# A change to a kernel

A Trainium2 kernel in raw Bass for eight cores. Each change is traced through the code before it is run; then its result is given, and at the end why.

## The inputs

From the reference program:

~~~python
kernel_name = 'mk_macaron_d1_jaxref_r8_66164c'
_drawn_inputs = setup_inputs
def setup_inputs(seed: int=0):
    np.random.seed(seed)
    _w = jnp.asarray
    def _L0_attn_setup():
        import jax, jax.numpy as jnp
        import numpy as np
        B, S, E, H, D = (1, 256, 128, 16, 64)
        LAM_INIT = 0.8
        LN_EPS = 1e-05
        key = jax.random.key(seed)
        ks = jax.random.split(key, 6)
        w = 0.02
        return {'X': jax.random.normal(ks[0], (B, S, E), dtype=jnp.float32), 'Wq': jax.random.normal(ks[1], (H, E, 2 * D), dtype=jnp.float32) * w, 'bq': jnp.zeros((H, 2 * D), dtype=jnp.float32), 'Wk': jax.random.normal(ks[2], (H, E, 2 * D), dtype=jnp.float32) * w, 'bk': jnp.zeros((H, 2 * D), dtype=jnp.float32), 'Wv': jax.random.normal(ks[3], (H, E, D), dtype=jnp.float32) * w, 'bv': jnp.zeros((H, D), dtype=jnp.float32), 'Wo': jax.random.normal(ks[4], (H * D, E), dtype=jnp.float32) * w, 'bo': jnp.zeros((E,), dtype=jnp.float32), 'gamma': jnp.ones((E,), dtype=jnp.float32), 'beta': jnp.zeros((E,), dtype=jnp.float32), 'lam': jnp.float32(0.5)}
    _L0_attn_in = _L0_attn_setup()
    def _L0_ffn_setup():
        import jax, jax.numpy as jnp
        import numpy as np
        NUM_EXPERTS = 8
        HIDDEN = 128
        FFN = 512
        BATCH = 2
        SEQ = 256
        key = jax.random.key(seed)
        k_x, k_g, k_u, k_d = jax.random.split(key, 4)
        scale_in = 1.0 / np.sqrt(HIDDEN)
        scale_mid = 1.0 / np.sqrt(FFN)
        return {'hidden_states': jax.random.normal(k_x, (BATCH, SEQ, HIDDEN), dtype=jnp.float32), 'Wg': jax.random.normal(k_g, (NUM_EXPERTS, HIDDEN, FFN), dtype=jnp.float32) * scale_in, 'Wu': jax.random.normal(k_u, (NUM_EXPERTS, HIDDEN, FFN), dtype=jnp.float32) * scale_in, 'Wd': jax.random.normal(k_d, (NUM_EXPERTS, FFN, HIDDEN), dtype=jnp.float32) * scale_mid}
    _L0_ffn_in = _L0_ffn_setup()
    _d = {'L0_attn_X': _L0_attn_in['X'], 'L0_attn_Wq': _L0_attn_in['Wq'], 'L0_attn_bq': _L0_attn_in['bq'], 'L0_attn_Wk': _L0_attn_in['Wk'], 'L0_attn_bk': _L0_attn_in['bk'], 'L0_attn_Wv': _L0_attn_in['Wv'], 'L0_attn_bv': _L0_attn_in['bv'], 'L0_attn_Wo': _L0_attn_in['Wo'], 'L0_attn_bo': _L0_attn_in['bo'], 'L0_attn_gamma': _L0_attn_in['gamma'], 'L0_attn_beta': _L0_attn_in['beta'], 'L0_attn_lam': _L0_attn_in['lam'], 'L0_ffn_Wg': _L0_ffn_in['Wg'], 'L0_ffn_Wu': _L0_ffn_in['Wu'], 'L0_ffn_Wd': _L0_ffn_in['Wd']}
    _x0 = _d['L0_attn_X']
    _d['L0_attn_X'] = jax.random.normal(jax.random.fold_in(jax.random.key(seed), 1), (8, 512, 128), dtype=_x0.dtype)
    del _x0
    return _d
def setup_inputs(seed=0):
    import zlib
    import numpy as np
    out = dict(_drawn_inputs(seed))
    spreads = {'L0_attn_bq': (0.0, 0.8),
     'L0_attn_bk': (0.0, 2.0),
     'L0_attn_bv': (0.0, 0.672),
     'L0_attn_bo': (0.0, 0.27),
     'L0_attn_gamma': (1.0, 0.577),
     'L0_attn_beta': (0.0, 0.605)}
    factors = {'L0_attn_Wq': 8.0, 'L0_attn_Wk': 8.0, 'L0_attn_Wv': 7.524}
    for name, (base, spread) in spreads.items():
        noise = np.random.default_rng([zlib.crc32(name.encode()), seed]).standard_normal(out[name].shape)
        drawn = base * np.exp(spread * noise) if base else spread * noise
        out[name] = jnp.asarray(drawn.astype(out[name].dtype))
    for name, factor in factors.items():
        out[name] = (out[name] * factor).astype(out[name].dtype)
    return out
~~~

## The kernel

This version passes the check below. Parts that the changes do not touch are left out, as marked.

~~~python
from contextlib import ExitStack
import concourse.bass as bass
from concourse import mybir
F32 = mybir.dt.float32
F32R = mybir.dt.float32r
ALU = mybir.AluOpType
ACT = mybir.ActivationFunctionType
AX_X = mybir.AxisListType.X
P = 128
CORES = 8
LN_EPS = 1e-5
FFN_SCALE = 0.5
ATTN_SCALE = 1.0 - 0.8
DMA = 16
def f32(ap):
    return ap.bitcast(F32)
def three_pass(nc, out, w_hi, w_lo, m_hi, m_lo, start, stop, low_ready=None, same_group=False):
    nc.tensor.matmul(out, w_hi, m_hi, start=start, stop=False, skip_group_check=same_group)
    nc.tensor.matmul(out, w_lo, m_hi, start=False, stop=False, skip_group_check=same_group)
    if low_ready is not None:
        nc.tensor.wait_ge(*low_ready)
    return nc.tensor.matmul(out, w_hi, m_lo, start=False, stop=stop, skip_group_check=same_group)
def wait(engine, semaphore, count):
    if count > 0:
        engine.wait_ge(semaphore, count)
class Memory:
    def __init__(self, nc, ctx):
        self.nc, self.ctx = nc, ctx
    def sb(self, name, shape, dt=F32):
        return self.ctx.enter_context(self.nc.sbuf_tensor(name, shape, dt))
    def ps(self, name, shape):
        return self.ctx.enter_context(self.nc.psum_tensor(name, shape, F32))
    def sem(self, name):
        return self.ctx.enter_context(self.nc.semaphore(name))
# ... lines 35 to 37 left out
def program(nc, m, ctx, X, Wq, bq, Wk, bk, Wv, bv, Wo, bo, gamma, beta, lam, Wg, Wu, Wd, out):
    NE, E, F = Wg.shape
    S = X.shape[1]
    J = S // P
    H, _, D2 = Wq.shape
    D = Wv.shape[2]
# ... lines 44 to 46 left out
    PAIRS = H // 2
    QT = J
    SLOTS = H * QT
# ... lines 50 to 53 left out
    KB, HB = 3, 4
    E1, E2 = 5, 4
    HALF_SLOTS = 4
    HALVES = 2
    HALF = J // HALVES
    HS = HALF * P
# ... lines 60 to 64 left out
    turn_T, y = m.sb("turn_T", [P, S]), m.sb("y", [P, J, E])
# ... lines 66 to 69 left out
    wqk_hi, wqk_lo = m.sb("wqk_hi", [P, H, 2 * P], F32R), m.sb("wqk_lo", [P, H, 2 * P], F32R)
    wv_hi, wv_lo = m.sb("wv_hi", [P, H, D], F32R), m.sb("wv_lo", [P, H, D], F32R)
    wo_hi, wo_lo = m.sb("wo_hi", [P, PAIRS, E], F32R), m.sb("wo_lo", [P, PAIRS, E], F32R)
    bq_s, bk_s, bo_s = m.sb("bq_s", [P, H]), m.sb("bk_s", [P, H]), m.sb("bo_s", [P, 1])
    bv_s = m.sb("bv_s", [P, PAIRS])
    BIAS_ROWS = 2 * H + PAIRS + 1
    bias_rows = m.sb("bias_rows", [BIAS_ROWS, P])
    raw_lam, minus_lam, one_minus_lam = m.sb("raw_lam", [P, 1]), m.sb("minus_lam", [P, 1]), m.sb("one_minus_lam", [P, 1])
    gamma_b, beta_b = m.sb("gamma_b", [P, 1, E]), m.sb("beta_b", [P, 1, E])
# ... lines 79 to 85 stand in the diff
    QK, V, O = H * 2 * P, H * D, PAIRS * E
# ... lines 87 to 93 stand in the diff
    psA = [m.ps(f"psA{i}", [P, 2, S]) for i in range(2)]
    psT, psO, psY, psM = m.ps("psT", [P, J, P]), m.ps("psO", [P, S]), m.ps("psY", [P, S]), m.ps("psM", [P, S])
    psG, psU = [psA[0][:, n] for n in range(2)], [psA[1][:, n] for n in range(2)]
    psD = psY
    psH = [psM[:, 0:HS], psO[:, 0:HS]]
    tiles = [slice(half * HALF, (half + 1) * HALF) for half in range(HALVES)]
    cols = [slice(half * HS, (half + 1) * HS) for half in range(HALVES)]
    ident_done, out_done = m.sem("ident_done"), m.sem("out_done")
    x_in = [m.sem(f"x_in{half}") for half in range(HALVES)]
    loaded = [m.sem(f"loaded{s}") for s in range(RING)]
    first_in = [[m.sem(f"first_in{u}_{k}") for k in range(3)] for u in range(RING)]
    w_hi_done, w_first, w_split, w_hi_dve = m.sem("w_hi_done"), m.sem("w_first"), m.sem("w_split"), m.sem("w_hi_dve")
    in_bias, in_rows, rows_turned = m.sem("in_bias"), m.sem("in_rows"), m.sem("rows_turned")
    a_hi_done, a_lo_done, bias_done = m.sem("a_hi_done"), m.sem("a_lo_done"), m.sem("bias_done")
    stats_done, mean_done, var_done, rstd_done = m.sem("stats_done"), m.sem("mean_done"), m.sem("var_done"), m.sem("rstd_done")
    z_done, zT_done, z_hi_done, z_lo_done = m.sem("z_done"), m.sem("zT_done"), m.sem("z_hi_done"), m.sem("z_lo_done")
    g_done, u_done, d_done = m.sem("g_done"), m.sem("u_done"), m.sem("d_done")
    gate_done, hid_done, h_hi_done, h_lo_done = m.sem("gate_done"), m.sem("hid_done"), m.sem("h_hi_done"), m.sem("h_lo_done")
    dT_copied, dT_back, x_done = m.sem("dT_copied"), m.sem("dT_back"), m.sem("x_done")
# ... lines 113 to 120 stand in the diff
        m.sem(n) for n in ("y_T_done", "y_turned", "y_scaled", "residual_done", "x2_done"))
    NORMS = [("z", 0, 0), ("z", 0, 1), ("z", 1, 0), ("z", 1, 1), ("y", 0, 0), ("y", 0, 1), ("z", 2, 0), ("z", 2, 1)]
    X_v, out_v = X[0].rearrange("(p j) e -> p j e", j=J), out[0].rearrange("(p j) e -> p j e", j=J)
    A_PIECES = [(kind, 4 * n, 4 * n + 4) for n in range(H // 4) for kind in "qk"]
    A_PIECES += [("v", 0, H // 2), ("v", H // 2, H), ("o", 0, PAIRS // 2), ("o", PAIRS // 2, PAIRS)]
    A_STEP = {FC * (2 + n // 2) + 1 + n % 2: piece for n, piece in enumerate(A_PIECES)}
    a_in = [m.sem(f"a_in{n}") for n in range(len(A_PIECES))]
# ... lines 128 to 130 left out
    def piece_of(piece):
        kind, first, end = piece
        at = slice(first, end)
# ... lines 134 to 137 left out
        cols = slice(0, P) if kind == "q" else slice(P, 2 * P)
# ... lines 139 to 145 left out
        u = NE * f + e + 1
        return (u, (0, 1, None, 2)[r]) if c < NC and r != 2 and e > 0 and u < PASSES * NE and (f, c) != (0, NC - 1) else None
    def loads(u):
        return 3 * DMA * (u // RING)
    def lo_count(u):
        return 3 * u
# ... lines 152 to 164 stand in the diff
        return m_filled, M_ORDER.index(use) + 1
    def read(use):
        if use[0] == "v":
            on = on_vector(use)
            return (v_read_dve if on else v_read_act), sum(on_vector(("v", k)) == on for k in range(use[1] + 1))
        return m_read, M_HEADS.index(use) + 1
# ... lines 171 to 225 stand in the diff
        def load_use(u):
            s = u % RING
            if u == RING:
                sp.wait_ge(w_first, 3)
            elif u > RING:
                sp.wait_ge(w_split, lo_count(u - RING))
            landed = first_in[u] if u < RING else [loaded[s]] * 3
            sp.dma_start(raw[0][:, s], Wg[u % NE]).then_inc(landed[0], DMA)
            sp.dma_start(raw[1][:, s], Wu[u % NE]).then_inc(landed[1], DMA)
            sp.dma_start(raw[2][:, s].rearrange("p (c n) -> p c n", c=FC),
                         Wd[u % NE].rearrange("(c p) n -> p c n", p=P)).then_inc(landed[2], DMA)
        def load_piece(n):
            kind, first, end = A_PIECES[n]
            at = slice(first, end)
            if kind == "v":
                sp.dma_start(raw_v[:, at], Wv[at].rearrange("h e d -> e h d")).then_inc(a_in[n], DMA)
            elif kind == "o":
                sp.dma_start(raw_o[:, at], Wo.rearrange("(g p) e -> p g e", p=P)[:, at]).then_inc(a_in[n], DMA)
            elif kind == "q":
                sp.dma_start(raw_qk[:, at, 0:P], Wq[at].rearrange("h e c -> e h c")).then_inc(a_in[n], DMA)
            else:
                sp.dma_start(raw_qk[:, at, P:2 * P], Wk[at].rearrange("h e c -> e h c")).then_inc(a_in[n], DMA)
        def load_rows():
            sp.dma_start(bias_rows[0:H], bq).then_inc(in_rows, DMA)
            sp.dma_start(bias_rows[H:2 * H], bk).then_inc(in_rows, DMA)
            sp.dma_start(bias_rows[2 * H:2 * H + PAIRS], bv.rearrange("(g n) d -> g (n d)", n=2)).then_inc(in_rows, DMA)
            sp.dma_start(bias_rows[2 * H + PAIRS:BIAS_ROWS], bo.rearrange("(a e) -> a e", a=1)).then_inc(in_rows, DMA)
        def load_biases():
            with nc.allow_non_contiguous_dma("one value for all partitions, once"):
                sp.dma_start(gamma_b[:, 0], gamma.rearrange("(a e) -> a e", a=1).to_broadcast([P, E])).then_inc(in_bias, DMA)
                sp.dma_start(beta_b[:, 0], beta.rearrange("(a e) -> a e", a=1).to_broadcast([P, E])).then_inc(in_bias, DMA)
                sp.dma_start(raw_lam[:], lam.rearrange("(a b) -> a b", a=1).to_broadcast([P, 1])).then_inc(in_bias, DMA)
        def load_x(half):
            sp.dma_start(x_a[:, tiles[half]], X_v[:, tiles[half]]).then_inc(x_in[half], DMA)
# ... lines 260 to 263 left out
        load_rows()
        for u in range(2, NE + RING):
            load_use(u)
            for n in (2 * u - 4, 2 * u - 3):
                if n < len(A_PIECES):
# ... lines 269 to 274 stand in the diff
            sp.wait_ge(x_done, HALVES + half + 1)
            sp.dma_start(out_v[:, tiles[half]], x_b[:, tiles[half]]).then_inc(out_done, DMA)
        sp.wait_ge(out_done, HALVES * DMA)
    @block.gpsimd
    def _(pool):
        def norm_scale(norm):
            n, at = NORMS.index(norm), tiles[norm[2]]
            pool.wait_ge(var_done, n + 1)
            nc.gpsimd.tensor_tensor(rstd[:, at], var_eps[:, at], minus_half[:, at], ALU.pow).then_inc(rstd_done, 1)
        def split_low(u, k):
            if u == LATE_U:
                pool.wait_ge(w_hi_dve, k + 1)
            else:
                pool.wait_ge(w_hi_done, 3 * (u if u < LATE_U else u - 1) + k + 1)
            nc.gpsimd.tensor_tensor(w_lo[k][:, u % RING], raw[k][:, u % RING], f32(w_hi[k][:, u % RING]),
                                    ALU.subtract).then_inc(w_split, 1)
        def split_attention(n, piece):
# ... lines 292 to 295 left out
            nc.gpsimd.tensor_tensor(lo, source, f32(hi), ALU.subtract).then_inc(a_lo_done, 1)
        def feed_forward(f):
            for c in range(NC):
                if (due := split_due(f, c)) is not None:
                    split_low(*due)
# ... lines 301 to 315 stand in the diff
        pool.wait_ge(ident_done, 2)
        nc.gpsimd.affine_select(out=ident[:], in_=ident[:], compare_op=ALU.not_equal, fill=1.0, base=0,
                                pattern=[[-1, P]], channel_multiplier=1).then_inc(ident_done, 1)
        pool.wait_ge(ident_done, 3)
        for norm in NORMS[0:2]:
            norm_scale(norm)
        for k in range(3):
            split_low(1, k)
# ... lines 324 to 336 stand in the diff
    @block.vector
    def _(dve):
        def norm_stats(norm, part):
            n, at = NORMS.index(norm), tiles[norm[2]]
            if norm[0:2] == ("z", 1):
                dve.wait_ge(x_done, norm[2] + 1)
            if norm[0:2] == ("z", 0):
                dve.wait_ge(x_in[norm[2]], DMA)
# ... lines 345 to 352 left out
            nc.vector.tensor_scalar(var_eps[:, at], mv[:, at, 1], LN_EPS, None, ALU.add).then_inc(var_done, 1)
        def norm_z(norm, part):
            dve.wait_ge(rstd_done, NORMS.index(norm) + 1)
# ... lines 356 to 384 left out
        def low_h(g):
            dve.wait_ge(h_hi_done, g + 1)
            nc.vector.tensor_tensor(h_lo[g % NH], hid[:, g % 2], f32(h_hi[g % NH]), ALU.subtract).then_inc(h_lo_done, 1)
        def feed_forward(f, x_from, x_to):
            for c in range(NC + 1):
# ... lines 390 to 397 left out
                if f == 0 and c - 1 in A_STEP and A_STEP[c - 1][0] == "q":
                    split_q(A_PIECES.index(A_STEP[c - 1]), A_STEP[c - 1])
            for half in range(HALVES):
                at = tiles[half]
                dve.wait_ge(dT_back, HALVES * f + half + 1)
                nc.vector.scalar_tensor_tensor(x_to[:, at], psH[half].rearrange("p (j e) -> p j e", e=E), FFN_SCALE, x_from[:, at],
                                               ALU.mult, ALU.add).then_inc(x_done, 1)
        def low_m(use, psM_=psM[:]):
            kind, k = use
# ... lines 407 to 442 stand in the diff
        def output_stats(half):
            dve.wait_ge(y_turned, half + 1)
            norm_stats(("y", 0, half), turned_y)
        def scale_output(half):
            for j in range(J)[tiles[half]]:
                last = nc.vector.scalar_tensor_tensor(y[:, j], turned_y(j), mv[:, j, 0:1], gamma_b[:, 0], ALU.subtract, ALU.mult)
            last.then_inc(y_scaled, 1)
        def output(half):
            dve.wait_ge(rstd_done, NORMS.index(("y", 0, half)) + 1)
            dve.wait_ge(y_scaled, half + 1)
            for j in range(J)[tiles[half]]:
                last = nc.vector.scalar_tensor_tensor(x_a[:, j], y[:, j], rstd[:, j:j + 1], x_a[:, j], ALU.mult, ALU.add)
            last.then_inc(x2_done, 1)
        def attention():
            for half in range(HALVES):
# ... lines 458 to 486 stand in the diff
                                           ALU.mult, ALU.add).then_inc(residual_done, 1)
            low_last_o(0)
            low_last_o(1)
            dve.wait_ge(residual_done, 1)
            output_stats(0)
# ... lines 492 to 509 left out
        for half in range(HALVES):
            norm_stats(("z", 0, half), lambda j: x_a[:, j])
        for half in range(HALVES):
# ... lines 513 to 522 left out
    def _(act):
# ... lines 524 to 546 left out
        def feed_forward(f):
# ... lines 548 to 560 left out
            for half in range(HALVES):
                nc.scalar.activation(turn_T[:, cols[half]], psD[:, cols[half]], ACT.Copy).then_inc(dT_copied, 1)
            if f == 0:
                split_high(NE, 2)
        def high_m(use, psM_=psM[:]):
            kind, k = use
            act.wait_ge(*filled(use))
# ... lines 568 to 577 stand in the diff
                act.wait_ge(*mixed(i - E2))
            for n, e in enumerate((e1[:, i % E1], e2[:, i % E2])):
                act.wait_ge(max_done, 2 * i + n + 1)
                nc.scalar.activation(e, psA[i % 2][:, n], ACT.Exp, bias=neg_max[:, i % E1, n:n + 1],
                                     accum_out=sums[:, i % E1, n:n + 1]).then_inc(exp_done, 1)
        def copy_p(i):
            h, qt = ORDER[i]
            wait(act, pv_done, (h - HB) // 2 + 1)
# ... lines 586 to 621 stand in the diff
        high_z(0, 0)
        split_high(0, 0)
        high_z(0, 1)
        split_high(0, 1)
        feed_forward(0)
        nc.scalar.activation(act_warm[:], ident[:, 0:1], ACT.Exp)
        for half in range(HALVES):
            high_z(1, half)
        attention()
        for half in range(HALVES):
# ... lines 632 to 634 left out
    def _(pe):
# ... lines 636 to 693 left out
        def turn_back(half):
            for j in range(HALF):
                last = nc.tensor.matmul(psH[half][:, j * P:(j + 1) * P], turn_T[:, half * HS + j * P:half * HS + (j + 1) * P], ident[:],
                                        start=True, stop=True, is_transpose=True)
            return last
        def fill_m(use, psM_=psM[:], low_ready=None):
            kind, k = use
            if kind == "v":
                half, st = divmod(k, J)
                at, heads = slice(st * P, (st + 1) * P), slice(half * HV, (half + 1) * HV)
                last = three_pass(nc, psM_, z_hi[:, at], z_lo[:, at], wv_hi[:, heads].rearrange("p h d -> p (h d)"),
                                  wv_lo[:, heads].rearrange("p h d -> p (h d)"), True, True)
            else:
                at = slice(0, P) if kind == "q" else slice(P, 2 * P)
                last = three_pass(nc, psM_, wqk_hi[:, k, at], wqk_lo[:, k, at], z_hi[:], z_lo[:], True, True, low_ready)
            last.then_inc(m_filled, 1)
        def score(i):
            h, qt = ORDER[i]
            at, n = slice(qt * P, (qt + 1) * P), h % KB
            if qt == 0:
                pe.wait_ge(m_hi, max(M_HEADS.index(("k", h)), M_HEADS.index(("q", h))) + 1)
            if i == 1:
                pe.wait_ge(*read(FIRST[2]))
            wait(pe, exp_done, 2 * (i - 1))
            for step, (q, k) in enumerate(((q_hi, k_hi), (q_hi, k_lo), (q_lo, k_hi))):
                if qt == 0 and step > 0:
                    pe.wait_ge(*read(("k" if step == 1 else "q", h)))
                for softmax, rows in enumerate((slice(0, D), slice(D, P))):
                    last = nc.tensor.matmul(psA[i % 2][:, softmax], q[rows, n, at], k[rows, n], start=step == 0, stop=step == 2)
                    if step == 2:
                        last.then_inc(scores, 1)
        def wait_copied(slots):
            by_vector = sum(copied_by_vector(s) for s in range(slots))
            wait(pe, copied_dve, by_vector)
            wait(pe, copied_act, slots - by_vector)
        def transpose_p(i):
# ... lines 730 to 743 stand in the diff
                last = nc.tensor.matmul(psO[head * D:(head + 1) * D], v_sb[:, kt, h], probs_kq[:, h % HB, kt],
                                        start=(kt == 0), stop=(kt == J - 1))
# ... lines 746 to 755 stand in the diff
                    h = 2 * LAST + head
                    last = nc.tensor.matmul(psH[half][head * D:(head + 1) * D], v_sb[:, kt, h], probs_kq[:, h % HB, kt, cols[half]],
                                            start=(kt == 0), stop=(kt == J - 1))
            last.then_inc(pv_done, 1)
        def project_last(half):
# ... lines 761 to 771 stand in the diff
            pe.wait_ge(z_hi_done, 2 * HALVES)
# ... lines 773 to 798 stand in the diff
        transpose_z(1)
        attention()
        transpose_z(2)
        feed_forward(1, 2)
_INS = ["L0_attn_X", "L0_attn_Wq", "L0_attn_bq", "L0_attn_Wk", "L0_attn_bk", "L0_attn_Wv", "L0_attn_bv", "L0_attn_Wo",
# ... lines 804 to 823 left out
~~~

## The check

Each version is built for the chip and then run in the instruction-level simulator with its race detector on. The run must end, and the outputs must be finite and agree with the reference within bounds. A version can fail by a data race, a semaphore race, a deadlock, NaN or inf, wrong values, a read of memory that it has not written, or a refusal by the build. The simulator fills memory that was never written with NaN and refuses most reads of bytes that still belong to an earlier tile. The race detector takes semaphore waits and drains, with what follows from them, as order. Queue order serves between TensorE's matmuls and transposes, except in the row-tile case below; on another engine it does not order a compute instruction's write after an earlier compute instruction's read, whatever the distance. It also counts as data races, when nothing orders them, two engines on one PSUM bank and 32-partition quadrant, reads included; two matmuls from different row tiles of one tiling mode into one bank and quadrant; and two Pool instructions in which different Q7 cores both read or both write the same 16 partitions, the cores being counted from each operand's start partition. A wait on an engine's compute instruction covers its earlier compute instructions. Most reads of SBUF or PSUM bytes last written under another tensor's name are refused, padding included.

## Change 1, to the kernel above

~~~diff
--- before.py
+++ after.py
@@ -79,7 +79,8 @@
     q_hi, q_lo = m.sb("q_hi", [P, KB, S], F32R), m.sb("q_lo", [P, KB, S], F32R)
     k_hi, k_lo = m.sb("k_hi", [P, KB, S], F32R), m.sb("k_lo", [P, KB, S], F32R)
     v_sb = m.sb("v_sb", [P, J, H, D])
-    neg_max, sums, recips = m.sb("neg_max", [P, E1, 2]), m.sb("sums", [P, E1, 2]), m.sb("recips", [P, E1, 2])
+    neg_max, sums = m.sb("neg_max", [P, E1, 2]), m.sb("sums", [P, E1, 2])
+    recips, ratio = m.sb("recips", [P, SLOTS, 2]), m.sb("ratio", [P, E1])
     e1, e2 = m.sb("e1", [P, E1, S]), m.sb("e2", [P, E2, S])
     room = m.sb("room", [P, HB * J * S])
     probs_kq = room[:].rearrange("p (n k q) -> p n k q", n=HB, k=J)
@@ -87,7 +88,9 @@
     raw_qk = room[:, 0:QK].rearrange("p (h c) -> p h c", h=H)
     raw_v = room[:, QK:QK + V].rearrange("p (h d) -> p h d", h=H)
     raw_o = room[:, QK + V:QK + V + O].rearrange("p (g e) -> p g e", e=E)
-    o_hi, o_lo = m.sb("o_hi", [P, S], F32R), m.sb("o_lo", [P, S], F32R)
+    o_raw, o_scale = m.sb("o_raw", [P, S]), m.sb("o_scale", [P, S])
+    scale_rows = nc.dram_tensor("scale_rows", (PAIRS, 2, S), F32, kind="Internal").ap()
+    o_hi, o_lo = ([w[:, 2 * g:2 * g + 2].rearrange("p h c -> p (h c)") for g in range(PAIRS)] for w in (wqk_hi, wqk_lo))
     gate, hid = e1[:, 0:2], e1[:, 2:4]
     held = [t[:, n] for t in (k_hi, k_lo, q_hi, q_lo) for n in range(KB)]
     h_hi, h_lo = held[0:NH], held[NH:2 * NH]
@@ -113,8 +116,8 @@
     m_filled, m_hi, m_read = m.sem("m_filled"), m.sem("m_hi"), m.sem("m_read")
     v_read_act, v_read_dve = m.sem("v_read_act"), m.sem("v_read_dve")
     scores, max_done, exp_done, recip_done = m.sem("scores"), m.sem("max_done"), m.sem("exp_done"), m.sem("recip_done")
-    e1_scaled, e2_dve, e2_pool, probs_dve, probs_pool = (
-        m.sem(n) for n in ("e1_scaled", "e2_dve", "e2_pool", "probs_dve", "probs_pool"))
+    ratio_done, rows_out, rows_in, o_raw_done = m.sem("ratio_done"), m.sem("rows_out"), m.sem("rows_in"), m.sem("o_raw_done")
+    e2_scaled, probs_dve, probs_pool = m.sem("e2_scaled"), m.sem("probs_dve"), m.sem("probs_pool")
     probs_T, copied_act, copied_dve = m.sem("probs_T"), m.sem("copied_act"), m.sem("copied_dve")
     pv_done, o_hi_done, o_lo_done, wo_done = m.sem("pv_done"), m.sem("o_hi_done"), m.sem("o_lo_done"), m.sem("wo_done")
     y_T_done, y_turned, y_scaled, residual_done, x2_done = (
@@ -152,13 +155,17 @@
     FIRST = [("k", 0), ("q", 0), ("k", 1), ("q", 1)]
     FIRST_BANK = [psT[:].rearrange("p k q -> p (k q)"), psO[:], psA[1][:, 0], psM[:]]
     HV = H // 2
-    M_AT = {2 * n + 1: ("v", n) for n in range(2 * J)}
-    for h in range(H - 2):
-        early = {H - 4: (0, 1), H - 3: (-1, 0)}.get(h, (0, 2))
-        M_AT[h * QT + early[0]] = ("k", h + 2)
-        M_AT[h * QT + early[1]] = ("q", h + 2)
-    M_ORDER = FIRST + [M_AT[i] for i in sorted(M_AT)]
-    M_HEADS = [use for use in M_ORDER if use[0] != "v"]
+    TURNS = SLOTS // 2
+    M_AT = {}
+    for h in range(H - 4):
+        M_AT[2 * h], M_AT[2 * h + 1] = ("k", h + 2), ("q", h + 2)
+    M_AT |= {2 * H - 8: ("k", H - 2), 2 * H - 7: ("q", H - 2), 2 * H - 6: ("k", H - 1), 2 * H - 5: ("q", H - 1)}
+    V_EARLY = [(("v", 0), psY), (("v", 1), psT)]
+    V_AT = {n: ("v", n + 2) for n in range(2 * J - 2)}
+    M_HEADS = FIRST + [M_AT[t] for t in sorted(M_AT)]
+    M_ORDER = FIRST + [use for use, _ in V_EARLY]
+    for t in range(TURNS):
+        M_ORDER += [at[t] for at in (M_AT, V_AT) if t in at]
     def v_of(bank):
         return bank.rearrange("p (h d) -> p h d", d=D)
     def filled(use):
@@ -171,55 +178,44 @@
     V_ON_DVE = (1, 3, 5, 7)
     def on_vector(use):
         return use[1] in V_ON_DVE
-    MIX, MIX_V, TURN, COPY, M_READ = 1, 3, 4, 5, 1
-    WEIGH = [(13, 13), (15, 13), (17, 14), (19, 14)]
-    O_HIGH, O_LOW, O_PROJECT = (20, 15), (21, 16), (22, 17)
+    TURN, COPY = 1, 2
+    WEIGH = [(6, 6), (7, 6), (8, 7), (9, 7)]
+    O_RAW, O_HIGH, O_LOW = (10, 8), (11, 8), (11, 8)
+    PROJECT = {30: 0, 31: 3}
     LAST = PAIRS - 1
     ORDER = [(h, qt) for h in range(2 * LAST) for qt in range(QT)] + [(2 * LAST + n, qt) for half in tiles for n in range(2) for qt in range(QT)[half]]
-    TURNED_LAST, COPIED_LAST = SLOTS + 1, SLOTS + 2
-    HALF_AT = (COPIED_LAST, COPIED_LAST + 1)
-    LAST_O_HIGH, LAST_PROJECT, LAST_Y, LAST_TURN = 1, 2, 3, 3
-    SPARE_T = SLOTS - HALF_SLOTS
-    ATTN_STEPS = HALF_AT[1] + LAST_TURN + 1
-    DVE_STEPS = COPIED_LAST + 1
+    HALF_ODD = SLOTS - 2 * QT
+    SPARE_T = SLOTS - HALF_SLOTS + 1
     LATE_U = NE + 1
-    LATE_STEP = {20: 0, 24: 1, 28: 2}
-    LAST_SPLIT = 10
-    def slot_due(i, lag):
-        return i - lag if 0 <= i - lag < SLOTS else None
-    def turned_at(i):
-        return [s for s in range(SLOTS) if min(s + TURN, TURNED_LAST) == i]
-    def copied_at(i):
-        return [s for s in range(SLOTS) if min(s + COPY, COPIED_LAST) == i]
-    def pair_due(i, lags):
+    LATE_TURN = {10: 0, 12: 1, 14: 2}
+    LAST_SPLIT = 5
+    def pair_due(t, lags):
         for g in range(LAST):
-            if i == 2 * QT * g + lags[g == LAST - 1]:
+            if t == QT * g + lags[g == LAST - 1]:
                 return g
         return None
     def bank_t(i):
         if i >= SPARE_T:
             n, bank = divmod(i - SPARE_T, 2)
             return psA[n][:, bank].rearrange("p (k q) -> p k q", q=P)
-        return psT[:]
-    def half_due(i, lag):
-        return HALF_AT.index(i - lag) if i - lag in HALF_AT else None
-    SCALED_V, SCALED_LESS, MIXED_V = (0, 2), (2,), (3,)
-    COPIED_V = (SLOTS - 3, SLOTS - 1)
-    def scaled_by_vector(i):
-        return i == SLOTS - 1 or i % QT in SCALED_V and i % (2 * QT) not in SCALED_LESS
+        if i % 2 == 0:
+            return psT[:]
+        return (psY if i < HALF_ODD else psM)[:].rearrange("p (k q) -> p k q", q=P)
+    MIXED_V = (5,)
+    COPIED_V = (3,)
+    def whole(i):
+        return i >= 2 * QT * LAST
+    def mixed_by_vector(i):
+        return whole(i) or i % 8 in MIXED_V
+    def scaled_by_pool(i):
+        return whole(i) or not mixed_by_vector(i)
     def copied_by_vector(i):
-        return i in COPIED_V
-    def mixed_by_vector(i):
-        return i % QT in MIXED_V
+        return not whole(i) and i % 4 in COPIED_V
     def count(which, i):
-        return sum(s % QT in which for s in range(i + 1))
-    def pool_mixed(i):
-        return i + 1 - count(MIXED_V, i)
-    def e2_scaled(i):
-        by_vector = sum(scaled_by_vector(s) for s in range(i + 1))
-        return (e2_dve, by_vector) if scaled_by_vector(i) else (e2_pool, i + 1 - by_vector)
+        return sum(which(s) for s in range(i + 1))
     def mixed(i):
-        return (probs_dve, count(MIXED_V, i)) if mixed_by_vector(i) else (probs_pool, pool_mixed(i))
+        by_vector = count(mixed_by_vector, i)
+        return (probs_dve, by_vector) if mixed_by_vector(i) else (probs_pool, i + 1 - by_vector)
     block = ctx.enter_context(nc.Block())
     @block.sync
     def _(sp):
@@ -269,6 +265,17 @@
                     load_piece(n)
             if u == 3:
                 load_biases()
+        for g in range(LAST):
+            slots = slice(2 * QT * g, 2 * QT * (g + 1))
+            sp.wait_ge(ratio_done, 2 * QT * (g + 1))
+            with nc.allow_non_contiguous_dma("one value for each row of a score tile"):
+                for n in range(2):
+                    sp.dma_start(scale_rows[g, n].rearrange("(t p) -> p t", p=P),
+                                 recips[:, 2 * QT * g + QT * n:2 * QT * g + QT * (n + 1), 0]).then_inc(rows_out, DMA)
+            sp.wait_ge(rows_out, 2 * DMA * (g + 1))
+            wait(sp, o_raw_done, g)
+            for n in range(2):
+                sp.dma_start(o_scale[n * D:(n + 1) * D], scale_rows[g, n].rearrange("(a q) -> a q", a=1).to_broadcast([D, S])).then_inc(rows_in, DMA)
         for u in range(NE + RING, PASSES * NE):
             load_use(u)
         for half in range(HALVES):
@@ -301,15 +308,15 @@
                 if f == 0 and c - 1 in A_STEP and A_STEP[c - 1][0] != "q":
                     split_attention(A_PIECES.index(A_STEP[c - 1]), A_STEP[c - 1])
         def mix(i):
-            r1, r2 = recips[:, i % E1, 0:1], recips[:, i % E1, 1:2]
-            pool.wait_ge(recip_done, i + 1)
-            if not mixed_by_vector(i):
-                nc.gpsimd.tensor_scalar(e1[:, i % E1], e1[:, i % E1], r1, 1.0, ALU.mult, ALU.mult).then_inc(e1_scaled, 1)
-            if not scaled_by_vector(i):
-                nc.gpsimd.tensor_scalar(e2[:, i % E2], e2[:, i % E2], r2, minus_lam[:], ALU.mult, ALU.mult).then_inc(e2_pool, 1)
-            if not mixed_by_vector(i):
-                pool.wait_ge(e1_scaled, pool_mixed(i))
-                pool.wait_ge(*e2_scaled(i))
+            if not scaled_by_pool(i):
+                return
+            if whole(i):
+                pool.wait_ge(recip_done, i + 1)
+                nc.gpsimd.tensor_scalar(e2[:, i % E2], e2[:, i % E2], recips[:, i, 1:2], minus_lam[:], ALU.mult, ALU.mult).then_inc(e2_scaled, 1)
+            else:
+                pool.wait_ge(ratio_done, i + 1)
+                nc.gpsimd.tensor_scalar(e2[:, i % E2], e2[:, i % E2], ratio[:, i % E1:i % E1 + 1], 1.0, ALU.mult, ALU.mult).then_inc(e2_scaled, 1)
+                pool.wait_ge(e2_scaled, count(scaled_by_pool, i))
                 nc.gpsimd.tensor_tensor(e1[:, i % E1], e1[:, i % E1], e2[:, i % E2], ALU.add).then_inc(probs_pool, 1)
         nc.gpsimd.memset(ident[:], 0.0).then_inc(ident_done, 1)
         nc.gpsimd.memset(minus_half[:], -0.5).then_inc(ident_done, 1)
@@ -324,13 +331,13 @@
         feed_forward(0)
         for norm in NORMS[2:4]:
             norm_scale(norm)
-        for i in range(SLOTS + MIX):
-            if (past := slot_due(i, MIX)) is not None:
-                mix(past)
-            if i == LAST_SPLIT:
+        for t in range(TURNS):
+            mix(2 * t)
+            mix(2 * t + 1)
+            if t == LAST_SPLIT:
                 split_low(NE, 2)
-            if i in LATE_STEP:
-                split_low(LATE_U, LATE_STEP[i])
+            if t in LATE_TURN:
+                split_low(LATE_U, LATE_TURN[t])
         for norm in NORMS[4:]:
             norm_scale(norm)
         feed_forward(1)
@@ -407,36 +414,46 @@
             dve.wait_ge(m_hi, M_HEADS.index(use) + 1)
             hi, lo, bias = (q_hi, q_lo, bq_s) if kind == "q" else (k_hi, k_lo, bk_s)
             nc.vector.scalar_tensor_tensor(lo[:, k % KB], psM_, bias[:, k:k + 1], f32(hi[:, k % KB]), ALU.add, ALU.subtract).then_inc(m_read, 1)
-        def copy_v(use):
+        def copy_v(use, bank=psO):
             half, st = divmod(use[1], J)
             dve.wait_ge(*filled(use))
-            nc.vector.tensor_copy(v_sb[:, st, half * HV:(half + 1) * HV], v_of(psM[:])).then_inc(v_read_dve, 1)
+            nc.vector.tensor_copy(v_sb[:, st, half * HV:(half + 1) * HV], v_of(bank[:].rearrange("p k q -> p (k q)") if bank is psT else bank[:])).then_inc(v_read_dve, 1)
         def maximum(i):
             for n in range(2):
                 dve.wait_ge(scores, 2 * i + n + 1)
                 nc.vector.tensor_reduce(neg_max[:, i % E1, n:n + 1], psA[i % 2][:, n], axis=AX_X, op=ALU.max, negate=True).then_inc(max_done, 1)
         def reciprocals(i):
             dve.wait_ge(exp_done, 2 * i + 2)
-            nc.vector.reciprocal(recips[:, i % E1], sums[:, i % E1]).then_inc(recip_done, 1)
-            if scaled_by_vector(i):
+            nc.vector.reciprocal(recips[:, i], sums[:, i % E1]).then_inc(recip_done, 1)
+            if not whole(i):
                 dve.wait_ge(recip_done, i + 1)
-                nc.vector.tensor_scalar(e2[:, i % E2], e2[:, i % E2], recips[:, i % E1, 1:2], minus_lam[:],
-                                        ALU.mult, ALU.mult).then_inc(e2_dve, 1)
+                nc.vector.tensor_scalar(ratio[:, i % E1:i % E1 + 1], sums[:, i % E1, 0:1], recips[:, i, 1:2], minus_lam[:],
+                                        ALU.mult, ALU.mult).then_inc(ratio_done, 1)
         def mix(i):
-            dve.wait_ge(*e2_scaled(i))
-            nc.vector.scalar_tensor_tensor(e1[:, i % E1], e1[:, i % E1], recips[:, i % E1, 0:1], e2[:, i % E2],
-                                           ALU.mult, ALU.add).then_inc(probs_dve, 1)
+            if whole(i):
+                dve.wait_ge(e2_scaled, count(scaled_by_pool, i))
+                nc.vector.scalar_tensor_tensor(e1[:, i % E1], e1[:, i % E1], recips[:, i, 0:1], e2[:, i % E2],
+                                               ALU.mult, ALU.add).then_inc(probs_dve, 1)
+            else:
+                dve.wait_ge(ratio_done, i + 1)
+                nc.vector.scalar_tensor_tensor(e1[:, i % E1], e2[:, i % E2], ratio[:, i % E1:i % E1 + 1], e1[:, i % E1],
+                                               ALU.mult, ALU.add).then_inc(probs_dve, 1)
         def copy_p(i):
             h, qt = ORDER[i]
             wait(dve, pv_done, (h - HB) // 2 + 1)
             dve.wait_ge(probs_T, i + 1)
             nc.vector.tensor_copy(probs_kq[:, h % HB, :, qt * P:(qt + 1) * P], bank_t(i)).then_inc(copied_dve, 1)
+        def raw_o(g):
+            dve.wait_ge(rows_in, 2 * DMA * (g + 1))
+            dve.wait_ge(pv_done, g + 1)
+            wait(dve, o_lo_done, g)
+            nc.vector.tensor_tensor(o_raw[:], psO[:], o_scale[:], ALU.mult).then_inc(o_raw_done, 1)
         def low_o(g):
             dve.wait_ge(o_hi_done, g + 1)
-            nc.vector.scalar_tensor_tensor(o_lo[:], psO[:], bv_s[:, g:g + 1], f32(o_hi[:]), ALU.add, ALU.subtract).then_inc(o_lo_done, 1)
+            nc.vector.scalar_tensor_tensor(o_lo[g], o_raw[:], bv_s[:, g:g + 1], f32(o_hi[g]), ALU.add, ALU.subtract).then_inc(o_lo_done, 1)
         def low_last_o(half):
             dve.wait_ge(o_hi_done, LAST + half + 1)
-            nc.vector.scalar_tensor_tensor(o_lo[:, cols[half]], psH[half], bv_s[:, LAST:LAST + 1], f32(o_hi[:, cols[half]]), ALU.add, ALU.subtract).then_inc(o_lo_done, 1)
+            nc.vector.scalar_tensor_tensor(o_lo[LAST][:, cols[half]], psH[half], bv_s[:, LAST:LAST + 1], f32(o_hi[LAST][:, cols[half]]), ALU.add, ALU.subtract).then_inc(o_lo_done, 1)
         def turned_y(j):
             half, n = divmod(j, HALF)
             return psH[half][:, n * P:(n + 1) * P]
@@ -458,29 +475,36 @@
                 low_z(1, half)
             for use, bank in zip(FIRST[:-1], FIRST_BANK):
                 low_m(use, bank)
-            for i in range(DVE_STEPS):
-                if i < SLOTS:
-                    maximum(i)
-                if i == 0:
-                    low_m(FIRST[-1], FIRST_BANK[-1])
-                if (past := slot_due(i, MIX)) is not None:
-                    reciprocals(past)
-                past = SLOTS - 1 if i == SLOTS else slot_due(i, MIX_V)
-                if past is not None and mixed_by_vector(past) and (past < SLOTS - 1 or i == SLOTS):
-                    mix(past)
-                if (g := pair_due(i, O_LOW)) is not None:
+            for t in range(TURNS + 1):
+                if t < TURNS:
+                    maximum(2 * t)
+                    if t == 0:
+                        low_m(FIRST[-1], FIRST_BANK[-1])
+                    maximum(2 * t + 1)
+                    if t == 0:
+                        for use, bank in V_EARLY:
+                            if on_vector(use):
+                                copy_v(use, bank)
+                    reciprocals(2 * t)
+                    reciprocals(2 * t + 1)
+                if t > 0:
+                    if t - 1 in M_AT:
+                        low_m(M_AT[t - 1])
+                    if t - 1 in V_AT and on_vector(V_AT[t - 1]):
+                        copy_v(V_AT[t - 1])
+                if (g := pair_due(t, O_RAW)) is not None:
+                    raw_o(g)
+                if t > 0:
+                    for past in (2 * t - 2, 2 * t - 1):
+                        if mixed_by_vector(past):
+                            mix(past)
+                for past in (2 * t - 2 * COPY, 2 * t - 2 * COPY + 1):
+                    if past >= 0 and copied_by_vector(past):
+                        copy_p(past)
+                if (g := pair_due(t, O_LOW)) is not None:
                     low_o(g)
-                if i - M_READ in M_AT:
-                    use = M_AT[i - M_READ]
-                    if use[0] != "v":
-                        low_m(use)
-                    elif on_vector(use):
-                        copy_v(use)
-                for past in copied_at(i):
-                    if copied_by_vector(past):
-                        copy_p(past)
-                if i in LATE_STEP:
-                    k = LATE_STEP[i]
+                if t in LATE_TURN:
+                    k = LATE_TURN[t]
                     dve.wait_ge(loaded[LATE_U % RING], loads(LATE_U))
                     nc.vector.tensor_copy(w_hi[k][:, LATE_U % RING], raw[k][:, LATE_U % RING]).then_inc(w_hi_dve, 1)
             nc.vector.scalar_tensor_tensor(x_a[:], beta_b[:].to_broadcast([P, J, E]), ATTN_SCALE, x_b[:],
@@ -568,10 +592,10 @@
             wait(act, scores, 2 * QT * (k - KB + 1))
             hi, bias = (q_hi, bq_s) if kind == "q" else (k_hi, bk_s)
             nc.scalar.activation(hi[:, k % KB], psM_, ACT.Identity, bias=bias[:, k:k + 1]).then_inc(m_hi, 1)
-        def copy_v(use):
+        def copy_v(use, bank=psO):
             half, st = divmod(use[1], J)
             act.wait_ge(*filled(use))
-            nc.scalar.activation(v_sb[:, st, half * HV:(half + 1) * HV], v_of(psM[:]), ACT.Copy).then_inc(v_read_act, 1)
+            nc.scalar.activation(v_sb[:, st, half * HV:(half + 1) * HV], v_of(bank[:]), ACT.Copy).then_inc(v_read_act, 1)
         def exps(i):
             wait(act, probs_T, i - E1 + 1)
             if i >= E2:
@@ -586,36 +610,41 @@
             act.wait_ge(probs_T, i + 1)
             nc.scalar.activation(probs_kq[:, h % HB, :, qt * P:(qt + 1) * P], bank_t(i), ACT.Copy).then_inc(copied_act, 1)
         def high_o(g):
-            wait(act, wo_done, g)
-            act.wait_ge(pv_done, g + 1)
-            nc.scalar.activation(o_hi[:], psO[:], ACT.Identity, bias=bv_s[:, g:g + 1]).then_inc(o_hi_done, 1)
+            act.wait_ge(o_raw_done, g + 1)
+            nc.scalar.activation(o_hi[g], o_raw[:], ACT.Identity, bias=bv_s[:, g:g + 1]).then_inc(o_hi_done, 1)
+        def high_last_o(half):
+            act.wait_ge(pv_done, LAST + half + 1)
+            nc.scalar.activation(o_hi[LAST][:, cols[half]], psH[half], ACT.Identity, bias=bv_s[:, LAST:LAST + 1]).then_inc(o_hi_done, 1)
+        def turn_y(half):
+            act.wait_ge(wo_done, LAST + half + 1)
+            nc.scalar.activation(turn_T[:, cols[half]], psY[:, cols[half]], ACT.Identity, bias=bo_s[:]).then_inc(y_T_done, 1)
         def attention():
             act.wait_ge(bias_done, 7)
             for use, bank in zip(FIRST, FIRST_BANK):
                 high_m(use, bank)
-            for i in range(ATTN_STEPS):
-                if i == COPY:
+            for t in range(TURNS + 2):
+                if t == COPY:
                     act.wait_ge(a_lo_done, len(A_PIECES))
-                for past in copied_at(i):
-                    if not copied_by_vector(past):
+                if t < TURNS:
+                    exps(2 * t)
+                    exps(2 * t + 1)
+                if t == 0:
+                    for use, bank in V_EARLY:
+                        if not on_vector(use):
+                            copy_v(use, bank)
+                if t - 1 in M_AT:
+                    high_m(M_AT[t - 1])
+                for past in (2 * t - 2 * COPY, 2 * t - 2 * COPY + 1):
+                    if past >= 0 and not copied_by_vector(past):
                         copy_p(past)
-                if i - M_READ in M_AT:
-                    use = M_AT[i - M_READ]
-                    if use[0] != "v":
-                        high_m(use)
-                    elif not on_vector(use):
-                        copy_v(use)
-                if i < SLOTS:
-                    exps(i)
-                if (g := pair_due(i, O_HIGH)) is not None:
+                if t - 1 in V_AT and not on_vector(V_AT[t - 1]):
+                    copy_v(V_AT[t - 1])
+                if (g := pair_due(t, O_HIGH)) is not None:
                     high_o(g)
-                if (half := half_due(i, LAST_O_HIGH)) is not None:
-                    act.wait_ge(wo_done, LAST)
-                    act.wait_ge(pv_done, LAST + half + 1)
-                    nc.scalar.activation(o_hi[:, cols[half]], psH[half], ACT.Identity, bias=bv_s[:, LAST:LAST + 1]).then_inc(o_hi_done, 1)
-                if (half := half_due(i, LAST_Y)) is not None:
-                    act.wait_ge(wo_done, LAST + half + 1)
-                    nc.scalar.activation(turn_T[:, cols[half]], psY[:, cols[half]], ACT.Identity, bias=bo_s[:]).then_inc(y_T_done, 1)
+            for half in range(HALVES):
+                high_last_o(half)
+            for half in range(HALVES):
+                turn_y(half)
             nc.scalar.activation(act_warm[:], ident[:, 0:1], ACT.Silu)
         act.wait_ge(ident_done, 3)
         nc.scalar.activation(act_warm[:], ident[:, 0:1], ACT.Silu)
@@ -730,14 +759,23 @@
             if i >= SPARE_T:
                 pe.wait_ge(exp_done, 2 * (SLOTS - 1 + (i - SPARE_T) // 2))
             else:
-                wait_copied(i)
+                wait_copied(i - 1)
+            if i == 0:
+                pe.wait_ge(*read(("v", 1)))
+            if i == 1:
+                pe.wait_ge(*read(("v", 0)))
+            if i == HALF_ODD + 1:
+                pe.wait_ge(*read(M_HEADS[-1]))
             pe.wait_ge(*mixed(i))
             for kt in range(J):
                 last = nc.tensor.matmul(bank_t(i)[:, kt], e1[:, i % E1, kt * P:(kt + 1) * P], ident[:], start=True, stop=True, is_transpose=True)
             last.then_inc(probs_T, 1)
         def weigh_v(g, kt):
             if kt == 0:
-                wait(pe, o_lo_done, g)
+                if g == 0:
+                    pe.wait_ge(*read(("v", 2 * J - 1)))
+                    pe.wait_ge(*read(("v", 2 * J - 2)))
+                wait(pe, o_raw_done, g)
                 wait_copied(2 * QT * (g + 1))
             for head in range(2):
                 h = 2 * g + head
@@ -746,10 +784,8 @@
             if kt == J - 1:
                 last.then_inc(pv_done, 1)
         def weigh_last(half):
-            if half == 0:
-                pe.wait_ge(*read(M_ORDER[-1]))
-            else:
-                pe.wait_ge(o_lo_done, LAST)
+            if half == 1:
+                pe.wait_ge(o_raw_done, LAST)
             wait_copied(SLOTS - 2 * QT + 2 * HALF * (half + 1))
             for kt in range(J):
                 for head in range(2):
@@ -761,11 +797,16 @@
             if half == 1:
                 pe.wait_ge(y_T_done, 1)
             pe.wait_ge(o_lo_done, LAST + half + 1)
-            three_pass(nc, psY[:, cols[half]], wo_hi[:, LAST], wo_lo[:, LAST], o_hi[:, cols[half]], o_lo[:, cols[half]],
+            three_pass(nc, psY[:, cols[half]], wo_hi[:, LAST], wo_lo[:, LAST], o_hi[LAST][:, cols[half]], o_lo[LAST][:, cols[half]],
                        False, True, same_group=half == 1).then_inc(wo_done, 1)
         def project_o(g):
+            if g == 0:
+                wait_copied(HALF_ODD)
             pe.wait_ge(o_lo_done, g + 1)
-            three_pass(nc, psY[:], wo_hi[:, g], wo_lo[:, g], o_hi[:], o_lo[:], g == 0, g == PAIRS - 1).then_inc(wo_done, 1)
+            three_pass(nc, psY[:], wo_hi[:, g], wo_lo[:, g], o_hi[g], o_lo[g], g == 0, False).then_inc(wo_done, 1)
+        def turn_y_back(half):
+            pe.wait_ge(y_T_done, half + 1)
+            turn_back(half).then_inc(y_turned, 1)
         def attention():
             pe.wait_ge(a_lo_done, len(A_PIECES))
             keep_clock(IDLE_TURNS[1][HALVES])
@@ -773,26 +814,41 @@
             for n, use in enumerate(FIRST):
                 fill_m(use, FIRST_BANK[n], (z_lo_done, 2 * HALVES) if n == 0 else None)
             score(0)
-            for i in range(ATTN_STEPS):
-                if i + 1 < SLOTS:
-                    score(i + 1)
-                for past in turned_at(i):
-                    transpose_p(past)
-                if i in M_AT:
-                    pe.wait_ge(*read(M_ORDER[M_ORDER.index(M_AT[i]) - 1]))
-                    fill_m(M_AT[i])
+            score(1)
+            for n, (use, bank) in enumerate(V_EARLY):
+                if bank is psT:
+                    pe.wait_ge(*read(FIRST[0]))
+                fill_m(use, FIRST_BANK[0] if bank is psT else bank[:])
+            for t in range(TURNS):
+                if t + 1 < TURNS:
+                    score(2 * t + 2)
+                    score(2 * t + 3)
+                if t >= TURN:
+                    transpose_p(2 * (t - TURN))
+                    transpose_p(2 * (t - TURN) + 1)
+                if t in M_AT:
+                    pe.wait_ge(*read(M_HEADS[M_HEADS.index(M_AT[t]) - 1]))
+                    fill_m(M_AT[t])
                 for kt, lag in enumerate(WEIGH):
-                    if (g := pair_due(i, lag)) is not None:
+                    if (g := pair_due(t, lag)) is not None:
                         weigh_v(g, kt)
-                if (g := pair_due(i, O_PROJECT)) is not None:
-                    project_o(g)
-                if i in HALF_AT:
-                    weigh_last(HALF_AT.index(i))
-                if (half := half_due(i, LAST_TURN)) is not None:
-                    pe.wait_ge(y_T_done, half + 1)
-                    turn_back(half).then_inc(y_turned, 1)
-                if (half := half_due(i, LAST_PROJECT)) is not None:
-                    project_last(half)
+                if t in V_AT:
+                    pe.wait_ge(*read(("v", V_AT[t][1] - 2) if V_AT[t][1] > 3 else FIRST[1]))
+                    if V_AT[t][1] > 2:
+                        pe.wait_ge(*read(("v", V_AT[t][1] - 1)))
+                    fill_m(V_AT[t], psO[:])
+                if t in PROJECT:
+                    for g in range(PROJECT[t], PROJECT.get(t + 1, LAST - 1)):
+                        project_o(g)
+            weigh_last(0)
+            transpose_p(SLOTS - 2)
+            transpose_p(SLOTS - 1)
+            project_o(LAST - 1)
+            weigh_last(1)
+            for half in range(HALVES):
+                project_last(half)
+            for half in range(HALVES):
+                turn_y_back(half)
         pe.wait_ge(ident_done, 3)
         transpose_z(0)
         feed_forward(0, 0)
~~~

### Trace

1. Hunks in order.
- `recips` becomes [P, 64, 2]; `ratio` [P, 5] is new.
- `o_raw`, `o_scale` and the DRAM tensor `scale_rows` are new; `o_hi`, `o_lo` become views of `wqk_hi`, `wqk_lo`.
- Semaphores: `ratio_done`, `rows_out`, `rows_in`, `o_raw_done`, `e2_scaled` replace `e1_scaled`, `e2_dve`, `e2_pool`.
- Schedule tables are rebuilt for 32 turns of two slots; V fills move to psY, psT and psO; odd transposes go to psY, then psM.
- SP: seven rounds of `recips` to DRAM and back into `o_scale`.
- Pool: `mix` by ratio. DVE: ratio, `raw_o`, new loop. ACT: new loop and tail. PE: new loop, `PROJECT`, new tail.

2. Constants: J=QT=4, H=16, SLOTS=64, LAST=7, TURNS=32, HALF_ODD=56, SPARE_T=61. SBUF grows by 472+20 bytes; `o_raw` and `o_scale` replace 4096 bytes by 4096. The total cannot be formed, and growth is small.

3. Algebra. `ratio` = s1·(1/s2)·minus_lam, `e1 + ratio·e2` goes to PV, and `raw_o` multiplies by 1/s1 per query. Is the layout right? `recips[:, 8g+4n:8g+4n+4, 0]` is [128,4] for head 2g+n, written as "(t p) -> p t", so the row is indexed by qt·128+p. It is broadcast to partitions n·64 onward, where `weigh_v` puts head n. Right. Slots 56 to 63 (`whole`) scale by r1 and r2 directly and skip `raw_o`. The values agree.

4. SP round g: `ratio_done` ≥ 8(g+1) covers the reciprocals, because each ratio waits `recip_done`. `rows_out` ≥ 32(g+1) is the full count of both writes, so the read back is ordered; the Trainium skill's DMA page demands such a completion wait. `wait(sp, o_raw_done, g)` protects `o_scale` from overwrite, and by then DVE has consumed `rows_in` 32g. No partial count can satisfy either wait. Ratios end at exactly 56 and g=6 asks for 56.

5. Could `o_hi[g]` overwrite weights still needed? Heads 2g, 2g+1 are last filled by turn 4g-1 (g=6: turn 23; heads 14, 15: turns 24 to 27). `high_o(g)` waits `o_raw_done`, hence `pv_done` g+1, a later matmul; the TensorE page says matmuls complete in order. The view is [P,512], same tensor name. `f32()` on it keeps 4-byte elements. Closed.

6. M and V order. PE issues FIRST, v0, v1, then per turn `M_AT[t]` and `V_AT[t]`; `M_ORDER` has that order, so `m_filled` counts match. v0 in psY waits on nothing printed; psY's FFN readers are ACT's copies into `turn_T`, which PE must have consumed to turn back; that wait is in left-out lines. v1 in psT waits `read(FIRST[0])`. v2 in psO waits `m_read` ≥ 2; v3 waits v2; v4 to v7 wait both predecessors. The first `weigh_v` waits v7 (DVE) and v6 (ACT), count 4 each.

7. Transposes. Slot 0 (psT) waits v1's read, slot 1 (psY) v0's. Slot i waits copies through i-2, the previous user of its bank. Slot 57 in psM waits `read(M_HEADS[-1])`, q15, read by DVE at turn 28; the transpose is at turn 29. Slot 59 waits copies through 57. Slot 61 takes psA[0] bank 0 after `exp_done` ≥ 126 (slot 62's exps), slot 63 psA[1] after 128. Their copies are all on ACT, with `wait_copied(64)` before the last weighing.

8. Ring reuse. `exps(i)` waits `probs_T` ≥ i-4 for e1 and sums, and `mixed(i-4)` for e2. The sums reader (ratio) precedes `mixed`. `ratio[i%5]` is rewritten by `reciprocals(i+5)`, which waits `exp_done`, hence `probs_T`, hence `mixed(i)`; this orders even DVE's own earlier read. `e2_scaled` counts only Pool's slots, and Pool runs them ascending. DVE's `mix` of slot 5 waits its own `ratio_done`. For `whole` slots the `e2_scaled` wait implies `recip_done`.

9. Deadlock, middle turn t=14. PE at 13 transposes 24, 25, mixed by Pool at turn 12. DVE at 14 takes maxima 28, 29 (scored by PE at 13), reciprocals after ACT's exps, `low_m(M_AT[13])`, then `raw_o(1)`, whose `pv_done` ≥ 2 comes from PE turn 13. `w_hi_dve` follows; Pool waits for it only after its own mixes 28, 29. PE at 14 needs `o_raw_done` ≥ 2 only from turn 14 on, for g=2. ACT's `high_o(1)` comes after its exps, `high_m` and copies, so DVE awaits nothing behind it before `raw_o(1)`. No cycle.

10. K and Q rings. Head k waits scores 8(k-2): k=15 waits 104, slots through 51, scored by PE at turn 25; the fill is at 26. Head 15's first score, slot 58, is issued at PE turn 28; q15 is filled at 27 and read by ACT and DVE at 28. Closed.

11. `probs_kq`: slot 16 (head 4) waits `pv_done` ≥ 1, produced at turn 9, copied at turn 10. DVE's first copy, slot 3, overwrites the raw attention weights without its own `a_lo_done` wait; it waits `probs_T` from PE, which waited `a_lo_done` at entry. Closed.

12. Single `o_raw`: `raw_o(g)` waits `o_lo_done` ≥ g, and `low_o` waits `o_hi_done`, so both readers are finished. `raw_o` has one PSUM input, which the PSUM page allows. The local function `raw_o` shadows the buffer only inside the vector block; printed DVE lines do not use the buffer there.

13. Projection. At t=30, g=0,1,2; at 31, 3,4,5. `project_o(0)` waits copies of 56 slots, so psY's transposes are read. `project_o(5)` waits `low_o(5)` at DVE turn 31, which needs only PE turn 30. psY then holds one accumulation, with start only at g=0.

14. Tail. `weigh_last(0)` in psM waits 60 copies, covering slot 59 there. Slots 62, 63 are mixed by DVE at turn 32 after `raw_o(6)`, whose `pv_done` 7 came at PE turn 31. `project_o(6)` needs `low_o(6)`, hence ACT's `high_o(6)` at 32, which precedes copies 62, 63 and needs neither. `weigh_last(1)` waits `o_raw_done` 7 and 64 copies. `project_last(0)` makes `wo_done` 8; `turn_y(0)` raises `y_T_done`, releasing `project_last(1)`. So ACT's psY read and PE's write stay apart. `turn_back` reuses psM and psO after `o_lo_done` 8 and 9.

15. Weighing: no race, cycle or value error is found. The riskiest new access is the `o_hi[g]` overlay, closed by `act.wait_ge(o_raw_done, g + 1)`; next is the DRAM round trip, closed by `sp.wait_ge(rows_out, 2 * DMA * (g + 1))`. Residual doubt lies in the left-out FFN lines and the memory total. The forecast is a pass.

Verdict before the run: it passes the check (chance of passing: 80 in 100).

### Result

The version passed the check.

## Why change 1 passed

A near version deadlocked:

~~~text
DeadlockException: Deadlock detected!
simulate(): machine quiescent with 24 timeline(s) still parked — deadlock:
  core 0 I-1456: parked on SemWait { wait: SyncWait { sync_type: semaphore, id: 145, ant_name: Some("scores"), wait_mode: sem_ge_imm, wait_value: Some(125), wait_reg: None }, receive_overhead_ns: 7 }
  core 0 I-157: parked on SemWait { wait: SyncWait { sync_type: semaphore, id: 152, ant_name: Some("o_raw_done"), wait_mode: sem_ge_imm, wait_value: Some(6), wait_reg: None }, receive_overhead_ns: 0 }
[cut]
~~~

From that version to this one:

~~~diff
--- before.py
+++ after.py
@@ -180,6 +180,6 @@
         return use[1] in V_ON_DVE
     TURN, COPY = 1, 2
-    WEIGH = [(6, 5), (7, 6), (8, 6), (9, 7)]
-    O_RAW, O_HIGH, O_LOW = (11, 9), (11, 9), (11, 9)
+    WEIGH = [(6, 6), (7, 6), (8, 7), (9, 7)]
+    O_RAW, O_HIGH, O_LOW = (10, 8), (11, 8), (11, 8)
     PROJECT = {30: 0, 31: 3}
     LAST = PAIRS - 1
@@ -477,6 +477,4 @@
                 low_m(use, bank)
             for t in range(TURNS + 1):
-                if t > 0:
-                    reciprocals(2 * t - 1)
                 if t < TURNS:
                     maximum(2 * t)
@@ -489,8 +487,6 @@
                                 copy_v(use, bank)
                     reciprocals(2 * t)
+                    reciprocals(2 * t + 1)
                 if t > 0:
-                    for past in (2 * t - 2, 2 * t - 1):
-                        if mixed_by_vector(past):
-                            mix(past)
                     if t - 1 in M_AT:
                         low_m(M_AT[t - 1])
@@ -499,4 +495,8 @@
                 if (g := pair_due(t, O_RAW)) is not None:
                     raw_o(g)
+                if t > 0:
+                    for past in (2 * t - 2, 2 * t - 1):
+                        if mixed_by_vector(past):
+                            mix(past)
                 for past in (2 * t - 2 * COPY, 2 * t - 2 * COPY + 1):
                     if past >= 0 and copied_by_vector(past):
@@ -633,9 +633,9 @@
                         if not on_vector(use):
                             copy_v(use, bank)
+                if t - 1 in M_AT:
+                    high_m(M_AT[t - 1])
                 for past in (2 * t - 2 * COPY, 2 * t - 2 * COPY + 1):
                     if past >= 0 and not copied_by_vector(past):
                         copy_p(past)
-                if t - 1 in M_AT:
-                    high_m(M_AT[t - 1])
                 if t - 1 in V_AT and not on_vector(V_AT[t - 1]):
                     copy_v(V_AT[t - 1])
~~~

The tightest new dependency is the last `weigh_v` pair. `weigh_v(6, 0)` holds PE's in-order queue on `wait(pe, o_raw_done, g)`, that is 6, which `raw_o(5)` on DVE must raise.

In the passing version `WEIGH` starts g=6 at turn 24+6=30. `O_RAW` puts `raw_o(5)` at turn 20+10=30. PE issues scores 62 and 63 earlier in that same turn, and `raw_o(5)` waits only for `pv_done` 6 (PE turn 29), SP's rows and DVE's own `low_o(4)` (turn 27), so neither engine waits for something behind the other.

The near version had `(6, 5)` and `(11, 9)`. PE then waits for `o_raw_done` 6 at turn 29, after scores 60 and 61. `raw_o(5)` moves to DVE turn 31, behind `maximum(62)`, which needs `scores` 2·62+1=125, issued by PE at turn 30. Moving `raw_o(5)` alone would not have helped: `weigh_v(5, 3)`, which raises `pv_done` 6, also falls on turn 29 (20+9), and the loop over `WEIGH` issues it after `weigh_v(6, 0)`. The parked waits for 125 and for 6 match. The message does not name their engines; among the printed lines only DVE's `maximum(62)` waits for 125, and the second could be PE or SP.

A later fault, not run: `O_RAW` and `O_LOW` put g=6 at turn 24+9=33, outside `range(TURNS + 1)`. Now it is 32. The deciding rule, from the code: both engines run their loops in order, so a wait must not precede work its producer needs.

On a chip. No chip run of this version is shown, and a pass in the simulator leaves that open.

The trace in hindsight. The forecast was right. Steps 13 and 14 come nearest: they close the late turns. The g=6 start was never tested: step 9's "No cycle." rests on turn 14, for g=2, whose spacing g=6 shares only because its first lag is also 6 here, and no step compares `weigh_v(6, 0)` with `raw_o(5)` at turn 30.

Step 9 is false in "its own mixes 28, 29": 29 % 8 = 5 is in `MIXED_V`, so Pool mixes only 28. Step 10 is false in "scored by PE at turn 25": slots 50 and 51 are scored at turn 24. Neither changes the verdict.

Step 6 rested on left-out lines for psY; step 15 named that and the memory total as open. The pass settles both for this simulator run.

To carry over. When a software-pipelined schedule gives the last group its own lags, compare that group's consumer turn with the previous group's producer turn on both in-order queues, and check that every lagged turn lies inside its engine's loop.
